# A change to a kernel

A Trainium2 kernel in raw Bass. Each change is traced through the code before it is run; then its result is given, and at the end why.

## The inputs

From the reference program:

~~~python
kernel_name = 'mk_cond_seq_d4_seqx_r2_5f41d9'
~~~

The reference program's inputs, by name, type and shape:

~~~text
x: float32 [2, 2048, 512]
cond_2048: float32 [2, 1024]
mask_BxS_ff1: float32 [2, 2048]
mask_BxS_ik0: int32 [2, 2048]
mask_BxSx1_fk1: float32 [2, 2048, 1]
L0_cond_ln_g: float32 [512]
L0_cond_ln_b: float32 [512]
L0_cond_ada_w: float32 [1536, 1024]
L0_cond_ada_b: float32 [1536]
L0_cond_in_proj_w: float32 [2048, 512]
L0_cond_conv_w: float32 [1024, 4]
L0_cond_conv_b: float32 [1024]
L0_cond_x_proj_w: float32 [96, 1024]
L0_cond_dt_proj_w: float32 [1024, 64]
L0_cond_dt_proj_b: float32 [1024]
L0_cond_A_log: float32 [1024, 16]
L0_cond_D_param: float32 [1024]
L0_cond_out_proj_w: float32 [512, 1024]
L1_cond_norm_w: float32 [512]
L1_cond_norm_b: float32 [512]
L1_cond_q_w: float32 [512, 512]
L1_cond_q_b: float32 [512]
L1_cond_k_w: float32 [512, 512]
L1_cond_k_b: float32 [512]
L1_cond_v_w: float32 [512, 512]
L1_cond_v_b: float32 [512]
L1_cond_emb_w: float32 [1024, 1024]
L1_cond_emb_b: float32 [1024]
L1_cond_sb_norm_w: float32 [512]
L1_cond_sb_norm_b: float32 [512]
L1_cond_out_w: float32 [512, 512]
L1_cond_out_b: float32 [512]
L2_cond_norm_scale: float32 [512]
L2_cond_norm_bias: float32 [512]
L2_cond_Wq: float32 [512, 512]
L2_cond_bq: float32 [512]
L2_cond_Wk: float32 [512, 512]
L2_cond_bk: float32 [512]
L2_cond_Wv: float32 [512, 512]
L2_cond_bv: float32 [512]
L2_cond_film_emb_W: float32 [1024, 1024]
L2_cond_film_emb_b: float32 [1024]
L2_cond_film_norm_scale: float32 [512]
L2_cond_film_norm_bias: float32 [512]
L2_cond_film_out_W: float32 [512, 512]
L2_cond_film_out_b: float32 [512]
L3_cond_ln_w: float32 [512]
L3_cond_ln_b: float32 [512]
L3_cond_Wq: float32 [512, 512]
L3_cond_bq: float32 [512]
L3_cond_Wk: float32 [512, 512]
L3_cond_bk: float32 [512]
L3_cond_Wv: float32 [512, 512]
L3_cond_bv: float32 [512]
L3_cond_W_emb: float32 [1024, 1024]
L3_cond_b_emb: float32 [1024]
L3_cond_ln2_w: float32 [512]
L3_cond_ln2_b: float32 [512]
L3_cond_W_out: float32 [512, 512]
L3_cond_b_out: float32 [512]
~~~

## The kernel

This version passes the check below. Parts that the changes do not touch are left out, as marked.

~~~python
from contextlib import ExitStack
import concourse.bass as bass
from concourse import mybir
F32 = mybir.dt.float32
F32R = mybir.dt.float32r
I32 = mybir.dt.int32
ACT = mybir.ActivationFunctionType
ALU = mybir.AluOpType
AX = mybir.AxisListType
P = 128
NB = 2
S = 2048
D = 512
KD = D // P
CH = 512
# ... lines 16 to 28 left out
        self.engine, self.sem, self.base, self.per, self.n = engine, sem, base, per, 0
# ... lines 30 to 38 left out
class Room:
# ... lines 40 to 42 left out
    def sb(self, name, shape, dt=F32):
        return self.ctx.enter_context(self.nc.sbuf_tensor(f"{self.stage}_{name}", shape, dt))
    def ps(self, name, shape, dt=F32):
        return self.ctx.enter_context(self.nc.psum_tensor(f"{self.stage}_{name}", shape, dt))
# ... lines 47 to 61 left out
def column(cols, name, first=0, count=None):
    at = 0
# ... lines 64 to 69 left out
    return bass.AP(tensor=vec.tensor, offset=vec.offset, ap=[[0, parts], [1, vec.shape[0]]])
# ... lines 71 to 81 left out
        self.keep, self.layer, self.w = keep, layer, w
        self.ps_row = banks[0:2]
        self.ps = banks[2][:, 0:2 * KD * NB].rearrange("p (t b) -> p t b", b=NB)
        self.row = r.sb(f"film{layer}_row", [NB, 2 * D])
# ... lines 86 to 93 left out
    for half in range(2):
# ... lines 95 to 101 left out
        mm = nc.tensor.transpose(f.ps[:, t, :], f.row[:, t * P:(t + 1) * P], f.keep["ident"][0:NB, 0:NB])
    mm.then_inc(f.made, 1)
def film_dve(nc, dve, f):
    _, bias, norm_w, norm_b = FILMS[f.layer]
    cols, col = f.keep["cols"], f.keep["film"][:, f.layer]
    on_batches = lambda v: v.unsqueeze(2).to_broadcast([P, KD, NB])
    for half in range(2):
# ... lines 109 to 111 left out
    for part in range(2):
        slot = part if f.layer else 1 - part
# ... lines 114 to 166 left out
def stage_mamba(nc, a, keep, out):
    with ExitStack() as ctx:
# ... lines 169 to 173 left out
        SLOTS = 3
        OUT_STEPS = [1, 4, 8, 11, 15, 18, 22, 25]
# ... lines 176 to 187 left out
        cols = keep["cols"]
# ... lines 189 to 218 left out
        bank = [r.ps(f"bank{i}", [P, CH]) for i in range(8)]
        ident, gate, neg_half = keep["ident"], keep["gate"], keep["neg_half"]
# ... lines 221 to 270 left out
        def _(pool):
# ... lines 272 to 278 left out
            def chunk(b, c, first, more):
                it = b * NC_B + c
                for i in range(CG):
# ... lines 282 to 284 left out
                    nc.gpsimd.tensor_tensor(hc[:, i % SLOTS, :, :], h[:, i % SLOTS, :, :],
                                            bc[:, N + g * G:N + (g + 1) * G, :], ALU.mult).then_inc(s["hc_done"], 1)
# ... lines 287 to 294 left out
        def _(act):
# ... lines 296 to 298 left out
            nc.scalar.activation(a_neg[:, :, :], a_log, ACT.Exp).then_inc(s["setup_done"], 1)
            act.wait_ge(s["setup_done"], 1)
            nc.scalar.activation(a_neg[:, :, :], a_neg[:, :, :], ACT.Copy, scale=-1.0).then_inc(s["setup_done"], 1)
            for half in range(2):
                nc.scalar.activation(pick[half * BC_ROWS:(half + 1) * BC_ROWS, :], ident[0:BC_ROWS, 0:BC_ROWS],
                                     ACT.Copy).then_inc(s["setup_done"], 1)
# ... lines 305 to 309 left out
            def start(b):
                act.wait_ge(s["turned"], b * NC_B * KD)
                for i, v in enumerate((fa, fb)):
                    nc.scalar.activation(film[:, i, :].unsqueeze(2), v[:, :, bass.ds(b, 1)], ACT.Copy).then_inc(s["film_set"], 1)
# ... lines 314 to 316 left out
            def chunk(b, c, first, more):
                it = b * NC_B + c
                own = Chain(act, s["own_act"], it, 2 * CT)
                for e in range(CT + 1):
                    if e < CT:
# ... lines 322 to 324 left out
                        nc.scalar.activation(x_ext[:, e % 2, CONV - 1:], bank[e % 4][:, :], ACT.Copy).then_inc(s["ext_copied"], 1)
# ... lines 326 to 331 left out
                nc.scalar.activation(dt_r[:, :], bank[6][0:RANK, :], ACT.Copy).then_inc(s["part_a_done"], 1)
                nc.scalar.activation(bc_parts[0:BC_ROWS, :], bank[6][RANK:RANK + BC_ROWS, :], ACT.Copy).then_inc(s["part_a_done"], 1)
# ... lines 334 to 348 left out
                for n in range(0, BC_ROWS, 2):
                    act.wait_ge(s["bc_mm"], it * BC_ROWS + n + 1)
                    nc.scalar.activation(bc[:, n, :], bank[n % 4][:, :], ACT.Copy).then_inc(s["bc_act_done"], 1)
                for i in range(CG):
# ... lines 353 to 355 left out
                    act.wait_ge(s["h_done"], it * CG + max(i - SLOTS + 1, 0))
                    for j in range(G):
                        n = g * G + j
                        last = nc.scalar.activation(da[i % SLOTS][:, j, :], dt[:, ct % 2, :], ACT.Exp, scale=a_neg[:, ct, n:n + 1])
                    last.then_inc(s["da_done"], 1)
# ... lines 361 to 373 left out
        def _(dve):
# ... lines 375 to 388 left out
            def add_residual(b, it, t):
                dve.wait_ge(s["out_mm"], it * TT + t + 1)
                nc.vector.tensor_tensor(bank[t][:, :], bank[t][:, :], gate[:, bass.ds(b, 1), :].rearrange("p a d -> p (a d)"),
                                        ALU.mult).then_inc(s["out_gated"], 1)
# ... lines 393 to 395 left out
            def normalise(it):
                dve.wait_ge(s["rstd_done"], it + 1)
                for t in range(TT):
                    last = nc.vector.tensor_scalar(x_in[:, t, :], x_in[:, t, :], mv[:, t, 0:1], rstd[:, t:t + 1],
                                                   ALU.subtract, ALU.mult)
                last.then_inc(s["x_normed"], 1)
# ... lines 402 to 406 left out
            def chunk(b, c, first, more):
# ... lines 408 to 410 left out
                for e in range(CT):
# ... lines 412 to 421 left out
                    for j in range(1, CONV):
                        own.wait()
                        last = nc.vector.scalar_tensor_tensor(out=conv[:, w, :], in0=x_ext[:, w, j:j + CH],
# ... lines 425 to 428 left out
                    last.then_inc(s["conv_done"], 1)
                dve.wait_ge(s["part_a_done"], it * 2 + 2)
                nc.vector.tensor_tensor(bc_parts[BC_ROWS:2 * BC_ROWS, :], bank[6][RANK:RANK + BC_ROWS, :],
                                        bc_parts[0:BC_ROWS, :].bitcast(F32), ALU.subtract).then_inc(s["part_b_done"], 1)
# ... lines 433 to 445 left out
                def drive(i):
# ... lines 447 to 453 left out
                    dve.wait_ge(s["hc_done"], it * CG + max(i - SLOTS + 1, 0))
                    if i >= SLOTS:
                        dve.wait_ge(own.sem, saved[i - SLOTS])
# ... lines 457 to 469 left out
                for i in range(CG):
# ... lines 471 to 478 left out
                    for j in range(G):
                        last = nc.vector.tensor_tensor_scan(h[:, i % SLOTS, j, :], da[i % SLOTS][:, j, :], h[:, i % SLOTS, j, :],
                                                            state[:, ct, g * G + j:g * G + j + 1], ALU.mult, ALU.add)
                    last.then_inc(s["h_done"], 1)
# ... lines 483 to 500 left out
        def _(pe):
# ... lines 502 to 521 left out
            def chunk(b, c, first, more):
# ... lines 523 to 545 left out
                for n in range(BC_ROWS):
                    if n >= 4:
                        done = s["bc_dve_done"] if n % 2 else s["bc_act_done"]
                        pe.wait_ge(done, it * N + n // 2 - 1)
                    nc.tensor.matmul(bank[n % 4][:, :], pick[:, n:n + 1].to_broadcast([2 * BC_ROWS, P]), bc_parts[:, :],
                                     start=True, stop=True).then_inc(s["bc_mm"], 1)
                for i in range(CG):
# ... lines 553 to 563 left out
                    if i in OUT_STEPS and not first:
                        t, half = divmod(OUT_STEPS.index(i), 2)
                        if t == 0 and half == 0:
                            pe.wait_ge(s["bc_act_done"], (it + 1) * N)
                            pe.wait_ge(s["bc_dve_done"], (it + 1) * N)
                        project_back(it - 1, t, half)
                    if i in Z_STEPS:
                        e = Z_STEPS.index(i)
                        if e == 0:
                            pe.wait_ge(s["wz_in"], (it + 1) * 16)
                            if first:
                                pe.wait_ge(s["bc_act_done"], (it + 1) * N)
                                pe.wait_ge(s["bc_dve_done"], (it + 1) * N)
                        if e < 2 and not first:
                            pe.wait_ge(s["out_done"], it * TT - TT + e + 1)
                        elif e >= 2:
# ... lines 580 to 596 left out
class Norm:
    def __init__(self, r, keep, banks=None):
# ... lines 599 to 604 left out
        self.bank = banks or [r.ps(f"norm_bank{i}", [P, CH]) for i in range(4)]
        self.ident, self.neg_half = keep["ident"], keep["neg_half"]
# ... lines 607 to 609 left out
def norm_load(sp, m, rows, it):
    sp.wait_ge(m.transposed, it * KD)
    sp.dma_start(m.x[:, :, :], rows[bass.ds(it * CH, CH), :].rearrange("(t p) d -> p t d", p=P)).then_inc(m.x_loaded, 16)
def norm_dve(nc, dve, m, own, it, src):
    for t in range(TT):
        last = nc.vector.bn_stats(m.stats[:, t, :], src(t))
    own.inc(last)
    own.wait()
    nc.vector.memset(m.var_eps[:, :], 0.0)
    for t in range(TT):
        last = nc.vector.bn_aggr(m.mv[:, t, :], m.stats[:, t, :])
    own.inc(last)
# ... lines 622 to 625 left out
    for t in range(TT):
        last = nc.vector.tensor_scalar(m.x[:, t, :], src(t), m.mv[:, t, 0:1], m.rstd[:, t:t + 1],
                                       ALU.subtract, ALU.mult)
    last.then_inc(m.x_normed, 1)
# ... lines 630 to 632 left out
def norm_pe(nc, pe, m, it, bank=None, read=None):
    pe.wait_ge(m.x_normed, it + 1)
    pe.wait_ge(m.turned, it * KD)
    for k in range(KD):
        if read:
            pe.wait_ge(*read(k))
        for t in range(TT):
            mm = nc.tensor.transpose((bank or m.bank)[k][:, t * P:(t + 1) * P], m.x[:, t, k * P:(k + 1) * P], m.ident[:, :])
        mm.then_inc(m.transposed, 1)
def norm_act(nc, act, m, it, func, scale, bias, bank=None):
# ... lines 643 to 645 left out
def take_film(nc, act, m, batch_film, film, b, film_set):
    act.wait_ge(m.turned, b * NC_B * KD)
    for i, v in enumerate(film):
        nc.scalar.activation(batch_film[:, i, :].unsqueeze(2), v[:, :, bass.ds(b, 1)], ACT.Copy).then_inc(film_set, 1)
# ... lines 650 to 656 left out
DH1 = D // H1
QT = S // P
NT = NB * QT
def stage_qkv(nc, a, keep, src, parts, mask_parts, v, spare):
    with ExitStack() as ctx:
# ... lines 662 to 671 left out
        bank = [r.ps(f"bank{i}", [P, CH]) for i in range(4)]
        w_in = [r.sem(f"w_in_{n}") for n in "qkv"]
        names = "small_in mask_done mask_stored v_mm v_biased v_done qk_mm full_done first_done second_done own_dve"
        s = {n: r.sem(n) for n in names.split()}
        stored = [r.sem(f"stored{i}") for i in range(2)]
        cols = keep["cols"]
        g, bvec = column(cols, "L1_cond_norm_w"), column(cols, "L1_cond_norm_b")
        qk_bias = [column(cols, "L1_cond_q_b"), column(cols, "L1_cond_k_b")]
# ... lines 680 to 682 left out
        films = [Film(r, keep, i + 1, spare[:, i * (QT // 2):(i + 1) * (QT // 2), :],
# ... lines 684 to 697 left out
        def _(pool):
            def chunk(it, c, more):
                for i in range(NQ):
                    which, mt = divmod(i, KD)
                    pool.wait_ge(s["second_done"], it * NQ + i + 1)
                    pool.dma_start(parts[which, :, mt * P:(mt + 1) * P, bass.ds(it * CH, CH)].rearrange("a p s -> p a s"),
# ... lines 704 to 709 left out
        def _(pe):
            def chunk(it, c, more):
# ... lines 712 to 719 left out
                for i in range(NQ):
                    which, mt = divmod(i, KD)
# ... lines 722 to 737 left out
        def _(act):
# ... lines 739 to 747 left out
            nc.scalar.activation(mrow_parts[:, 0, :], mrow[:, :], ACT.Copy).then_inc(s["mask_done"], 1)
# ... lines 749 to 751 left out
            with act.Fori(0, NB) as b:
                def chunk(it, c, more):
                    for t in range(TT):
                        act.wait_ge(s["v_biased"], it * TT + t + 1)
                        nc.scalar.activation(v[:, bass.ds(c * TT + t, 1), bass.ds(b * D, D)].rearrange("p a d -> p (a d)"),
                                             vb[:, t % 2, :], ACT.Copy,
                                             scale=mask[:, bass.ds(it * TT + t, 1)]).then_inc(s["v_done"], 1)
                    for i in range(NQ):
                        which, mt = divmod(i, KD)
# ... lines 761 to 766 left out
                        nc.scalar.activation(pair[:, i % 2, 0, :], full[:, i % 2, :], ACT.Copy).then_inc(s["first_done"], 1)
                    if more:
                        norm(it + 1)
                each_chunk(act, b, norm, chunk)
        @block.vector
        def _(dve):
            dve.wait_ge(s["small_in"], 48)
            nc.vector.tensor_scalar(mrow[:, :], mrow[:, :], 1e6, -1e6, ALU.mult, ALU.add).then_inc(s["mask_done"], 1)
            dve.wait_ge(s["mask_done"], 2)
            nc.vector.tensor_tensor(mrow_parts[:, 1, :], mrow[:, :], mrow_parts[:, 0, :].bitcast(F32), ALU.subtract).then_inc(s["mask_done"], 1)
            def norm(it):
                own = Chain(dve, s["own_dve"], it, DVE_NORM)
                dve.wait_ge(m.x_loaded, (it + 1) * 16)
                norm_dve(nc, dve, m, own, it, lambda t: m.x[:, t, :])
                own.end()
            def chunk(it, c, more):
                for t in range(TT):
                    dve.wait_ge(s["v_mm"], it * TT + t + 1)
                    dve.wait_ge(s["v_done"], it * TT + max(t - 1, 0))
                    nc.vector.tensor_tensor(vb[:, t % 2, :], bank[t % 2][:, :], v_b[:, :], ALU.add).then_inc(s["v_biased"], 1)
                for i in range(NQ):
                    dve.wait_ge(s["first_done"], it * NQ + i + 1)
                    nc.vector.tensor_tensor(pair[:, i % 2, 1, :], full[:, i % 2, :], pair[:, i % 2, 0, :].bitcast(F32),
                                            ALU.subtract).then_inc(s["second_done"], 1)
                    if i == NORM_AT and more:
                        norm(it + 1)
            with dve.Fori(0, NB) as b:
                each_chunk(dve, b, norm, chunk)
            for film in films:
                film_dve(nc, dve, film)
def stage_attention(nc, a, keep, parts, mask_parts, max_rows, v, y):
# ... lines 798 to 832 stand in the diff
            f = h * DH1
            at = bass.ds(b * S, S)
            part = lambda which, p: parts[which, p, bass.ds(f, DH1), at]
            sp.dma_start(k_st[slot][0:DH1, :].bitcast(F32), part(1, 0)).then_inc(s["stack_in"], 16)
            sp.dma_start(k_st[slot][DH1:2 * DH1, :].bitcast(F32), part(1, 1)).then_inc(s["stack_in"], 16)
            sp.dma_start(k_st[slot][2 * DH1:3 * DH1, :].bitcast(F32), part(1, 0)).then_inc(s["stack_in"], 16)
            sp.dma_start(k_st[slot][3 * DH1:3 * DH1 + 2, :].bitcast(F32), mask_parts[:, at]).then_inc(s["stack_in"], 16)
            sp.dma_start(q_st[slot][0:DH1, :].bitcast(F32), part(0, 0)).then_inc(s["stack_in"], 16)
            sp.dma_start(q_st[slot][DH1:2 * DH1, :].bitcast(F32), part(0, 0)).then_inc(s["stack_in"], 16)
            sp.dma_start(q_st[slot][2 * DH1:3 * DH1, :].bitcast(F32), part(0, 1)).then_inc(s["stack_in"], 16)
        NSTACK = 7
        def each_head(engine, head):
            head(0, 0, True, False)
            with engine.Fori(0, HEADS // 2 - 1) as i:
                head(2 * i + 1, 1, False, False)
                head(2 * i + 2, 0, False, False)
# ... lines 849 to 856 stand in the diff
                for slot in range(2):
                    hd = b * H1 + 2 * hp + slot
                    sp.wait_ge(s["stack_free"], hd + 2)
                    load_stacks(sp, b, 2 * hp + slot, slot)
                    sp.wait_ge(s["m_second"], hd + 1)
                    sp.dma_start(max_rows[slot].rearrange("a (q j) -> q a j", j=P), m_parts[:, :, :].bitcast(F32)).then_inc(s["m_stored"], 16)
                    sp.wait_ge(s["m_stored"], (hd + 1) * 16)
# ... lines 864 to 903 stand in the diff
                                 k_st[slot][0:ROWS_MAX, kc * CH:(kc + 1) * CH], start=True, stop=True).then_inc(s["max_mm"], 1)
            def turn_max(hd):
                pe.wait_ge(s["m_done"], hd + 1)
                nc.tensor.transpose(ps_max[0][0:QT, 0:P], m_all[:, :], keep["ident"][:, :]).then_inc(s["m_turned"], 1)
            def score_mm(hd, slot, st):
# ... lines 909 to 915 stand in the diff
                                          q_st[slot][0:ROWS, q0:q0 + CH], start=True, stop=True)
# ... lines 917 to 945 stand in the diff
                    if st + 1 < STEPS:
                        score_mm(hd, slot, st + 1)
# ... lines 948 to 979 stand in the diff
        def _(act):
            def first_part(hd):
                act.wait_ge(s["m_turned"], hd + 1)
                act.wait_ge(s["m_stored"], hd * 16)
                nc.scalar.activation(m_parts[:, 0, :], ps_max[0][0:QT, 0:P], ACT.Copy, scale=-1.0).then_inc(s["m_first"], 1)
# ... lines 985 to 1004 stand in the diff
        def _(dve):
            def reduce(hd, i):
                qt, kc = divmod(i, S // CH)
                dve.wait_ge(s["max_mm"], hd * NMAX + i + 1)
                nc.vector.tensor_reduce(mx[:, qt, kc:kc + 1], ps_max[i % 2][:, :], AX.X, ALU.max).then_inc(s["max_red"], 1)
            def all_max(hd):
                dve.wait_ge(s["max_red"], (hd + 1) * NMAX)
                dve.wait_ge(s["m_turned"], hd)
                nc.vector.tensor_reduce(m_all[:, :], mx[:, :, :], AX.X, ALU.max).then_inc(s["m_done"], 1)
            def second_part(hd):
                dve.wait_ge(s["m_first"], hd + 1)
# ... lines 1016 to 1052 stand in the diff
                    if NMAX - 1 in tiles:
# ... lines 1054 to 1064 stand in the diff
                nc.vector.memset(k_st[t][3 * DH1:ROWS, :].bitcast(F32), 1.0).then_inc(s["stack_free"], 1)
            for i in range(NMAX):
                reduce(0, i)
            all_max(0)
            second_part(0)
            each_head(dve, head)
def stage_out(nc, a, keep, film, w_name, b_name, y, src, out):
    with ExitStack() as ctx:
        r = Room(nc, ctx, f"out{film}")
        m = Norm(r, keep)
        w = r.sb("w", [P, KD, D])
        bias = r.sb("bias", [P, D])
        x_res = r.sb("x_res", [P, 4, D])
        bank = [r.ps(f"bank{i}", [P, CH]) for i in range(4)]
        batch_film = r.sb("batch_film", [P, 2, KD])
        names = "weights_in residual_in film_set o_mm biased out_done stored own_dve"
        s = {n: r.sem(n) for n in names.split()}
        fa, fb = keep["film"][:, film, 0], keep["film"][:, film, 1]
        film_3 = Film(r, keep, 3, r.sb("film3_w", [P, KC, 2 * D])[:, :, :], bank)
        block = ctx.enter_context(nc.Block())
        @block.sync
        def _(sp):
            sp.dma_start(w[:, :, :], a[w_name].rearrange("(k p) n -> p k n", p=P)).then_inc(s["weights_in"], 16)
            sp.dma_start(bias[:, :], row_on_all(a[b_name])).then_inc(s["weights_in"], 16)
            film_load(sp, film_3, a)
            with sp.Fori(0, NCH) as it:
                sp.wait_ge(s["stored"], it * 16 * TT)
                sp.dma_start(x_res[:, :, :], src[bass.ds(it * CH, CH), :].rearrange("(t p) d -> p t d", p=P)).then_inc(s["residual_in"], 16)
                for t in range(TT):
                    sp.wait_ge(s["out_done"], it * TT + t + 1)
                    sp.dma_start(out[bass.ds(it * CH + t * P, P), :], x_res[:, t, :]).then_inc(s["stored"], 16)
            sp.wait_ge(s["stored"], NCH * TT * 16)
# ... lines 1097 to 1101 left out
        def _(pe):
            pe.wait_ge(s["weights_in"], 32)
            def chunk(it, c, more):
                pe.wait_ge(m.turned, (it + 1) * KD)
                for t in range(TT):
# ... lines 1107 to 1110 left out
                    mm.then_inc(s["o_mm"], 1)
# ... lines 1112 to 1118 left out
        def _(act):
            with act.Fori(0, NB) as b:
                take_film(nc, act, m, batch_film, (fa, fb), b, s["film_set"])
                def norm(it):
                    act.wait_ge(s["o_mm"], it * TT)
# ... lines 1124 to 1126 left out
        def _(dve):
            dve.wait_ge(s["weights_in"], 32)
            with dve.Fori(0, NB) as b:
                def norm(it, c):
                    own = Chain(dve, s["own_dve"], it, DVE_NORM)
                    norm_dve(nc, dve, m, own, it, lambda t: y[:, bass.ds(c * TT + t, 1), bass.ds(b * D, D)].rearrange("p a d -> p (a d)"))
                    own.end()
                def chunk(it, c, more):
                    for t in range(TT):
                        dve.wait_ge(s["o_mm"], it * TT + t + 1)
# ... lines 1137 to 1144 left out
def stage_linear(nc, a, keep, layer, heads, names_of, int_mask, over_v, src, out):
    with ExitStack() as ctx:
        r = Room(nc, ctx, f"lin{layer}")
        dh = D // heads
        ident = keep["ident"]
        tb = [r.ps(f"turn_bank{i}", [P, CH]) for i in range(4)]
        mb = [r.ps(f"mm_bank{i}", [P, CH]) for i in range(4)]
# ... lines 1152 to 1157 left out
        v_all = r.sb("v_all", [P, QT, D])
# ... lines 1159 to 1176 left out
        names = ("small_in blocks_set mask_set q_mm q_biased q_max q_exp q_done q_turned qt_done k_mm k_done k_reduced v_mm "
                 "v_biased v_done mask_loaded mask_made kmax_done kexp_done k_scaled k_turned kn_act kn_dve kv_mm kv_done y_mm "
                 "o_mm biased out_done residual_in stored film_set own_dve own_norm own2_dve")
        s = {n: r.sem(n) for n in names.split()}
        cols = keep["cols"]
        g, bvec, k_bias = (column(cols, names_of[n]) for n in ("norm_w", "norm_b", "bk"))
# ... lines 1183 to 1189 left out
        def _(sp):
            with sp.Fori(0, NB) as b:
                def start(it):
# ... lines 1193 to 1195 left out
                    sp.dma_start(mask_row[:, :], row_on_all(mask_flat[bass.ds(it * CH, CH)])).then_inc(s["mask_loaded"], 16)
                each_chunk(sp, b, start, lambda it, c, more: start(it + 1) if more else None)
                for c in range(NC_B):
                    it = b * NC_B + c
                    sp.wait_ge(s["stored"], it * 16)
                    sp.dma_start(x_res[:, :, :], src[bass.ds(it * CH, CH), :].rearrange("(t p) d -> p t d", p=P)).then_inc(s["residual_in"], 16)
                    sp.wait_ge(s["out_done"], (it + 1) * TT)
                    sp.dma_start(out[bass.ds(it * CH, CH), :].rearrange("(t p) d -> p t d", p=P), x_res[:, :, :]).then_inc(s["stored"], 16)
# ... lines 1204 to 1216 left out
        def _(pe):
            with pe.Fori(0, NB) as b:
# ... lines 1219 to 1221 left out
                def chunk(it, c, more):
# ... lines 1223 to 1246 left out
                    for k in range(KD):
                        pe.wait_ge(m1.turned, (it + 1) * KD + (k + 1 if more else 0))
                        for t in range(TT):
                            mm = nc.tensor.transpose(tb[k][:, t * P:(t + 1) * P], q[:, t, k * P:(k + 1) * P], ident[:, :])
# ... lines 1251 to 1254 left out
                pe.wait_ge(s["v_done"], (b + 1) * QT)
# ... lines 1256 to 1258 left out
                def turn_k(tt):
                    if tt >= 4:
                        pe.wait_ge(s["kn_dve" if tt % 2 else "kn_act"], b * (QT // 2) + tt // 2 - 1)
                    for mt in range(KD):
                        mm = nc.tensor.transpose(tb[tt % 4][:, mt * P:(mt + 1) * P], k_t[:, mt, tt * P:(tt + 1) * P], ident[:, :])
# ... lines 1264 to 1266 left out
                for tt in range(QT):
                    if tt + 2 < QT:
                        turn_k(tt + 2)
                    pe.wait_ge(s["kn_dve" if tt % 2 else "kn_act"], b * (QT // 2) + tt // 2 + 1)
                    for mt in range(KD):
                        k_part = kn[:, tt % 4, mt * P:(mt + 1) * P]
                        v_part = v_all[:, tt, mt * P:(mt + 1) * P]
                        mm = nc.tensor.matmul(mb[0][:, mt * P:(mt + 1) * P], v_part if over_v else k_part,
                                              k_part if over_v else v_part, start=(tt == 0 and mt == 0),
                                              stop=(tt == QT - 1), skip_group_check=True)
# ... lines 1277 to 1287 left out
                for c in range(NC_B):
# ... lines 1289 to 1293 left out
                    for t in range(TT):
# ... lines 1295 to 1297 left out
                        mm.then_inc(s["o_mm"], 1)
        @block.scalar
        def _(act):
# ... lines 1301 to 1306 left out
            with act.Fori(0, NB) as b:
# ... lines 1308 to 1310 left out
                def chunk(it, c, more):
                    act.wait_ge(s["q_max"], it + 1)
                    nc.scalar.activation(q[:, :, :], q[:, :, :], ACT.Exp).then_inc(s["q_exp"], 1)
                    act.wait_ge(s["kv_mm"], b * QT)
                    for t in range(TT):
                        act.wait_ge(s["v_biased"], it * TT + t + 1)
                        nc.scalar.activation(v_all[:, bass.ds(c * TT + t, 1), :].rearrange("p a d -> p (a d)"), vb[:, t % 2, :], ACT.Copy,
                                             scale=mask_col[:, bass.ds(it * TT + t, 1)]).then_inc(s["v_done"], 1)
                    if more:
                        norm(it + 1)
                    for k in range(KD):
                        act.wait_ge(s["q_turned"], it * KD + k + 1)
                        nc.scalar.activation(q_t[:, k, bass.ds(c * CH, CH)], tb[k][:, :], ACT.Copy).then_inc(s["qt_done"], 1)
# ... lines 1324 to 1328 left out
                for tt in range(0, QT, 2):
                    act.wait_ge(s["k_turned"], b * QT + tt + 1)
                    if tt >= 4:
                        act.wait_ge(s["kv_mm"], b * QT + tt - 3)
                    nc.scalar.activation(kn[:, tt % 4, :], tb[tt % 4][:, :], ACT.Copy).then_inc(s["kn_act"], 1)
                take_film(nc, act, m2, batch_film, (fa, fb), b, s["film_set"])
                for c in range(NC_B):
                    it = b * NC_B + c
                    act.wait_ge(s["o_mm"], it * TT)
# ... lines 1338 to 1340 left out
        def _(dve):
# ... lines 1342 to 1347 left out
            with dve.Fori(0, NB) as b:
# ... lines 1349 to 1353 left out
                def chunk(it, c, more):
# ... lines 1355 to 1357 left out
                    if int_mask:
                        nc.vector.tensor_scalar(mask_add[:, :], mask_row[:, :], 1.0, -3.0e38, ALU.is_equal, ALU.mult).then_inc(s["mask_made"], 1)
                    else:
                        nc.vector.tensor_scalar(mask_add[:, :], mask_row[:, :], 1e6, -1e6, ALU.mult, ALU.add).then_inc(s["mask_made"], 1)
# ... lines 1362 to 1370 left out
                    nc.vector.tensor_tensor(heads_view, heads_view, wide(q_red), ALU.subtract).then_inc(s["q_max"], 1)
                    for t in range(TT):
# ... lines 1373 to 1375 left out
                        if t == 1:
# ... lines 1377 to 1381 left out
                            nc.vector.tensor_tensor(heads_view, heads_view, wide(q_den), ALU.mult).then_inc(s["q_done"], 1)
# ... lines 1383 to 1389 left out
                    for mt in range(KD):
                        dve.wait_ge(s["k_done"], it * KD + mt + 1)
                        nc.vector.tensor_reduce(k_maxes[:, mt, bass.ds(c, 1)], k_t[:, mt, bass.ds(c * CH, CH)], AX.X, ALU.max).then_inc(s["k_reduced"], 1)
# ... lines 1393 to 1399 left out
                nc.vector.tensor_scalar(k_max[:, :], k_max[:, :], -1.0, None, ALU.mult).then_inc(s["kmax_done"], 1)
# ... lines 1401 to 1403 left out
                for mt in range(KD if over_v else 0):
                    nc.vector.tensor_scalar(k_t[:, mt, :], k_t[:, mt, :], k_rec[:, mt:mt + 1], None, ALU.mult).then_inc(s["k_scaled"], 1)
                for tt in range(1, QT, 2):
                    dve.wait_ge(s["k_turned"], b * QT + tt + 1)
                    if tt >= 4:
                        dve.wait_ge(s["kv_mm"], b * QT + tt - 3)
                    nc.vector.tensor_copy(kn[:, tt % 4, :], tb[tt % 4][:, :]).then_inc(s["kn_dve"], 1)
                dve.wait_ge(s["kv_mm"], (b + 1) * QT)
                own.wait()
                for mt in range(KD):
                    nc.vector.scalar_tensor_tensor(out=kv[:, mt, :], in0=mb[0][:, mt * P:(mt + 1) * P],
                                                   scalar=1.0 if over_v else k_rec[:, mt:mt + 1],
                                                   in1=blocks[:, :], op0=ALU.mult, op1=ALU.mult).then_inc(s["kv_done"], 1)
# ... lines 1417 to 1421 left out
                for c in range(NC_B):
# ... lines 1423 to 1425 left out
                    for t in range(TT):
                        dve.wait_ge(s["o_mm"], it * TT + t + 1)
# ... lines 1428 to 1439 left out
        def sb(name, shape):
            return ctx.enter_context(nc.sbuf_tensor(name, shape, F32))
        def dram(name, shape):
            return nc.dram_tensor(name, shape, F32, kind="Internal").ap()
        keep = {"cols": sb("cols", [P, NCOLS]),
                "film": sb("film", [P, NB * 2, 2, KD, NB]),
                "silu": sb("silu", [P, KC, NB]),
                "gate": sb("gate", [P, NB, D]),
                "ident": sb("ident", [P, P]),
                "neg_half": sb("neg_half", [P, TT])}
# ... lines 1450 to 1493 left out
~~~

## The check

Each version is built for the chip and then run in the instruction-level simulator with its race detector on. The run must end, and the outputs must be finite and agree with the reference within bounds. A version can fail by a data race, a semaphore race, a deadlock, NaN or inf, wrong values, a read of memory that it has not written, or a refusal by the build. The simulator fills memory that was never written with NaN and refuses most reads of bytes that still belong to an earlier tile.

## Change 1, to the kernel above

~~~diff
--- before.py
+++ after.py
@@ -798,35 +798,33 @@
     with ExitStack() as ctx:
         r = Room(nc, ctx, "attn")
         ROWS_MAX, ROWS = 3 * DH1 + 2, 3 * DH1 + 4
-        VW = 2 * DH1 + 1
+        VW = DH1 + 1
         HALF = S // 2
         STEPS = 2 * QT
         NMAX = QT * (S // CH)
-        FIRST_MAX, MAX_STEPS = 3, 25
-        TURN_MAX, TURN_0 = 28, 30
+        FIRST_MAX, MAX_STEPS = 5, 22
+        TURN_MAX = 28
+        COPY_O, TURN_O, READ_O = 1, 2, 3
         BUILD_V = 4
         HEADS = NB * H1
         JT = HALF // P
-        SLOTS = 3
-        DVE_COLS = 448
+        SLOTS = 4
+        COL = 64
         q_st = [r.sb(f"q_stack{i}", [ROWS, S], F32R) for i in range(2)]
         k_st = [r.sb(f"k_stack{i}", [ROWS, S], F32R) for i in range(2)]
         prob = [r.sb(f"prob{i}", [P, HALF]) for i in range(SLOTS)]
-        prob_a = [r.sb(f"prob_a{i}", [P, HALF], F32R) for i in range(2)]
-        prob_b = [r.sb(f"prob_b{i}", [P, HALF], F32R) for i in range(2)]
         mx = r.sb("mx", [P, QT, S // CH])
         m_all = r.sb("m_all", [P, QT])
         m_parts = r.sb("m_parts", [QT, 2, P], F32R)
         rden = r.sb("rden", [P, JT, 1])
-        v_h = [r.sb(f"v_h{i}", [P, QT, VW], F32R) for i in range(2)]
-        fold = r.sb("fold", [VW, DH1 + 1])
-        o_t = r.sb("o_t", [VW, HALF])
+        v_h = [r.sb(f"v_h{i}", [P, QT, VW]) for i in range(2)]
+        o_t = [r.sb(f"o_t{i}", [P, CH]) for i in range(2)]
         ps_max = [r.ps(f"ps_max{i}", [P, CH]) for i in range(2)]
         ps_s = [r.ps(f"ps_s{i}", [P, HALF]) for i in range(2)]
-        ps_o = r.ps("ps_o", [P, HALF])
-        o_nat = ps_max[1][:, 0:JT * (DH1 + 1)].rearrange("p (j e) -> p j e", e=DH1 + 1)
-        names = ("stack_free stack_in max_in max_mm max_red m_done m_turned m_first m_second m_stored s_mm a_done "
-                 "b_done_pool b_done_dve o_mm o_copied o_turned o_read v_first v_copied fold_set own_dve")
+        ps_o = [r.ps(f"ps_o{i}", [P, CH]) for i in range(2)]
+        o_nat = [t[:, 0:JT * VW].rearrange("p (j e) -> p j e", e=VW) for t in ps_o]
+        names = ("stack_free stack_in max_in max_mm max_red m_done m_turned m_first m_second m_stored s_mm exp_done "
+                 "o_mm o_copied o_turned o_read v_copied own_dve")
         s = {n: r.sem(n) for n in names.split()}
         block = ctx.enter_context(nc.Block())
         def load_stacks(sp, b, h, slot):
@@ -849,8 +847,8 @@
             head(HEADS - 1, 1, False, True)
         def max_tiles(st):
             return [i for i in range(NMAX) if FIRST_MAX + i * MAX_STEPS // NMAX == st]
-        def slot_free(hd, st):
-            return hd * STEPS + (st - SLOTS + 1 if st >= SLOTS else min(st, 1) - 1)
+        def some(count):
+            return not isinstance(count, int) or count > 0
         @block.sync
         def _(sp):
             with sp.Fori(0, NB) as b, sp.Fori(0, H1 // 2) as hp:
@@ -864,40 +862,22 @@
                     sp.dma_start(q_st[slot][3 * DH1 + 2:ROWS, :].bitcast(F32), max_rows[slot]).then_inc(s["max_in"], 16)
         @block.gpsimd
         def _(pool):
-            def first_v(hd, slot):
-                nc.gpsimd.tensor_copy(v_h[slot][:, :, 0:DH1], v[:, :, bass.ds(hd * DH1, DH1)]).then_inc(s["v_first"], 1)
-            def second_v(hd, slot):
-                nc.gpsimd.tensor_tensor(v_h[slot][:, :, DH1:2 * DH1], v[:, :, bass.ds(hd * DH1, DH1)], v_h[slot][:, :, 0:DH1].bitcast(F32),
-                                        ALU.subtract).then_inc(s["v_copied"], 1)
+            def take_v(hd, slot):
+                nc.gpsimd.tensor_copy(v_h[slot][:, :, 0:DH1], v[:, :, bass.ds(hd * DH1, DH1)]).then_inc(s["v_copied"], 1)
             def head(hd, slot, first, last):
-                for st in range(STEPS):
-                    if st == BUILD_V and not last:
-                        pool.wait_ge(s["o_mm"], hd * STEPS)
-                        first_v(hd + 1, 1 - slot)
-                        pool.wait_ge(s["v_first"], hd + 2)
-                    pool.wait_ge(s["a_done"], hd * STEPS + st + 1)
-                    if not (first and st < 2):
-                        pool.wait_ge(s["o_mm"], hd * STEPS + st - 1)
-                    nc.gpsimd.tensor_tensor(prob_b[st % 2][:, CH:], prob[st % SLOTS][:, CH:],
-                                            prob_a[st % 2][:, CH:].bitcast(F32), ALU.subtract).then_inc(s["b_done_pool"], 1)
-                    nc.gpsimd.tensor_tensor(prob_b[st % 2][:, DVE_COLS:CH], prob[st % SLOTS][:, DVE_COLS:CH],
-                                            prob_a[st % 2][:, DVE_COLS:CH].bitcast(F32), ALU.subtract).then_inc(s["b_done_pool"], 1)
-                    if st == BUILD_V and not last:
-                        second_v(hd + 1, 1 - slot)
+                if not last:
+                    pool.wait_ge(s["o_mm"], hd * STEPS)
+                    take_v(hd + 1, 1 - slot)
             for slot in range(2):
-                nc.gpsimd.memset(v_h[slot][:, :, 2 * DH1:VW].bitcast(F32), 1.0)
-            first_v(0, 0)
-            pool.wait_ge(s["v_first"], 1)
-            second_v(0, 0)
+                nc.gpsimd.memset(v_h[slot][:, :, DH1:VW], 1.0)
+            take_v(0, 0)
             each_head(pool, head)
         @block.tensor
         def _(pe):
-            def max_mm(hd, slot, i, first=False):
+            def max_mm(hd, slot, i):
                 if i == 0:
                     pe.wait_ge(s["stack_in"], (hd + 1) * NSTACK * 16)
                     pe.wait_ge(s["m_second"], hd)
-                    if not first:
-                        pe.wait_ge(s["o_read"], (hd - 1) * 2)
                 pe.wait_ge(s["max_red"], hd * NMAX + max(i - 1, 0))
                 qt, kc = divmod(i, S // CH)
                 nc.tensor.matmul(ps_max[i % 2][:, :], q_st[slot][0:ROWS_MAX, qt * P:(qt + 1) * P],
@@ -909,7 +889,7 @@
                 half, kt = divmod(st, QT)
                 if st == 0:
                     pe.wait_ge(s["max_in"], (hd + 1) * 16)
-                pe.wait_ge(s["a_done"], hd * STEPS + max(st - 1, 0))
+                pe.wait_ge(s["exp_done"], hd * STEPS + max(st - 1, 0))
                 for c in range(2):
                     q0 = half * HALF + c * CH
                     mm = nc.tensor.matmul(ps_s[st % 2][:, c * CH:(c + 1) * CH], k_st[slot][0:ROWS, kt * P:(kt + 1) * P],
@@ -917,29 +897,23 @@
                     if st == 0 and c == 0:
                         mm.then_inc(s["stack_free"], 1)
                 mm.then_inc(s["s_mm"], 1)
-            def pv_mm(hd, slot, st, c):
+            def pv_mm(hd, slot, st):
                 half, kt = divmod(st, QT)
-                if st == 0 and c == 0:
+                if st == 0:
                     pe.wait_ge(s["v_copied"], hd + 1)
-                if kt == 0:
-                    pe.wait_ge(s["o_copied"], hd * 4 + (c + 1 if half else 0))
-                pe.wait_ge(s["a_done"], hd * STEPS + st + 1)
-                cols = slice(c * CH, (c + 1) * CH)
-                nc.tensor.matmul(ps_o[0:VW, cols], v_h[slot][:, kt, :], prob_a[st % 2][:, cols], start=(kt == 0), stop=False)
-            def pv_rest(hd, slot, st, c):
-                half, kt = divmod(st, QT)
-                cols = slice(c * CH, (c + 1) * CH)
-                pe.wait_ge(s["b_done_pool"], (hd * STEPS + st) * 2 + (1 if c else 2))
-                if not c:
-                    pe.wait_ge(s["b_done_dve"], hd * STEPS + st + 1)
-                mm = nc.tensor.matmul(ps_o[0:VW, cols], v_h[slot][:, kt, :], prob_b[st % 2][:, cols],
-                                      start=False, stop=(kt == QT - 1))
-                if not c:
-                    mm.then_inc(s["o_mm"], 1)
-            def turn_o(done):
+                if kt == 0 and some(hd * 2 + half - 1):
+                    pe.wait_ge(s["o_read"], hd * 2 + half - 1)
+                pe.wait_ge(s["exp_done"], hd * STEPS + st + 1)
+                for c in range(2):
+                    mm = nc.tensor.matmul(ps_o[half][c * COL:c * COL + VW, :], v_h[slot][:, kt, :],
+                                          prob[st % SLOTS][:, c * CH:(c + 1) * CH], start=(kt == 0), stop=(kt == QT - 1))
+                mm.then_inc(s["o_mm"], 1)
+            def turn_o(done, half):
                 pe.wait_ge(s["o_copied"], (done + 1) * 2)
                 for j in range(JT):
-                    mm = nc.tensor.matmul(o_nat[:, j, :], o_t[:, j * P:(j + 1) * P], fold[:, :], start=True, stop=True)
+                    c, part = divmod(j, CH // P)
+                    at = slice(c * COL, c * COL + VW)
+                    mm = nc.tensor.transpose(o_nat[half][:, j, :], o_t[half][at, part * P:(part + 1) * P], keep["ident"][at, at])
                 mm.then_inc(s["o_turned"], 1)
             def head(hd, slot, first, last):
                 for st in range(STEPS):
@@ -948,32 +922,26 @@
                     elif not last:
                         score_mm(hd + 1, 1 - slot, 0)
                     tiles = [] if last else max_tiles(st)
-                    if st == 2 and not first:
-                        turn_o(hd * 2 - 1)
-                    before = (hd, slot, st - 1) if st else (hd - 1, 1 - slot, STEPS - 1)
-                    for j in range(4):
-                        if j < 3:
-                            for i in tiles[j:j + 1]:
-                                max_mm(hd + 1, 1 - slot, i)
-                        if st or not first:
-                            if j < 2:
-                                pv_mm(*before, j)
-                            else:
-                                pv_rest(*before, 3 - j)
+                    for i in tiles[:2]:
+                        max_mm(hd + 1, 1 - slot, i)
+                    if st:
+                        pv_mm(hd, slot, st - 1)
+                    elif not first:
+                        pv_mm(hd - 1, 1 - slot, STEPS - 1)
+                    for i in tiles[2:]:
+                        max_mm(hd + 1, 1 - slot, i)
+                    if st == TURN_O and not first:
+                        turn_o(hd * 2 - 1, 1)
+                    if st == QT + TURN_O:
+                        turn_o(hd * 2, 0)
                     if st == TURN_MAX and not last:
                         turn_max(hd + 1)
-                    if st == TURN_0:
-                        turn_o(hd * 2)
                 if last:
-                    for c in range(2):
-                        pv_mm(hd, slot, STEPS - 1, c)
-                    for c in (1, 0):
-                        pv_rest(hd, slot, STEPS - 1, c)
-                    turn_o(hd * 2 + 1)
+                    pv_mm(hd, slot, STEPS - 1)
+                    turn_o(hd * 2 + 1, 1)
             for i in range(NMAX):
-                max_mm(0, 0, i, True)
+                max_mm(0, 0, i)
             turn_max(0)
-            pe.wait_ge(s["fold_set"], 1)
             score_mm(0, 0, 0)
             each_head(pe, head)
         @block.scalar
@@ -985,20 +953,11 @@
             def head(hd, slot, first, last):
                 for st in range(STEPS):
                     act.wait_ge(s["s_mm"], hd * STEPS + st + 1)
-                    if not (first and st < SLOTS):
-                        act.wait_ge(s["b_done_pool"], slot_free(hd, st) * 2)
-                        act.wait_ge(s["b_done_dve"], slot_free(hd, st))
-                    nc.scalar.activation(prob[st % SLOTS][:, :], ps_s[st % 2][:, :], ACT.Exp)
-                    if not (first and st < 2):
-                        act.wait_ge(s["o_mm"], hd * STEPS + st - 1)
-                    nc.scalar.activation(prob_a[st % 2][:, :], ps_s[st % 2][:, :], ACT.Exp).then_inc(s["a_done"], 1)
+                    if some(hd * STEPS + st - SLOTS + 1):
+                        act.wait_ge(s["o_mm"], hd * STEPS + st - SLOTS + 1)
+                    nc.scalar.activation(prob[st % SLOTS][:, :], ps_s[st % 2][:, :], ACT.Exp).then_inc(s["exp_done"], 1)
                     if st == TURN_MAX and not last:
                         first_part(hd + 1)
-            ident = keep["ident"]
-            nc.scalar.activation(fold[0:DH1, 0:DH1], ident[0:DH1, 0:DH1], ACT.Copy)
-            nc.scalar.activation(fold[DH1:2 * DH1, 0:DH1], ident[DH1:2 * DH1, DH1:2 * DH1], ACT.Copy)
-            nc.scalar.activation(fold[0:2 * DH1, DH1:DH1 + 1], ident[0:2 * DH1, 2 * DH1:VW], ACT.Copy)
-            nc.scalar.activation(fold[2 * DH1:VW, :], ident[2 * DH1:VW, DH1:2 * DH1 + 1], ACT.Copy).then_inc(s["fold_set"], 1)
             first_part(0)
             each_head(act, head)
         @block.vector
@@ -1016,37 +975,30 @@
                 nc.vector.scalar_tensor_tensor(out=m_parts[:, 1, :], in0=ps_max[0][0:QT, 0:P], scalar=-1.0,
                                                in1=m_parts[:, 0, :].bitcast(F32), op0=ALU.mult, op1=ALU.subtract
                                                ).then_inc(s["m_second"], 1)
-            def copy_o(steps_done, done):
-                dve.wait_ge(s["o_mm"], steps_done)
-                if not (isinstance(done, int) and done == 0):
-                    dve.wait_ge(s["o_turned"], done)
+            def copy_o(done, half):
+                dve.wait_ge(s["o_mm"], (done + 1) * QT)
+                if some(done - 1):
+                    dve.wait_ge(s["o_turned"], done - 1)
                 for c in range(2):
-                    nc.vector.tensor_copy(o_t[:, c * CH:(c + 1) * CH], ps_o[0:VW, c * CH:(c + 1) * CH]).then_inc(s["o_copied"], 1)
+                    at = slice(c * COL, c * COL + VW)
+                    nc.vector.tensor_copy(o_t[half][at, :], ps_o[half][at, :]).then_inc(s["o_copied"], 1)
             def normalise(hd, half, done):
                 dve.wait_ge(s["o_turned"], done + 1)
                 dve.wait_ge(s["o_read"], done)
-                nc.vector.reciprocal(rden[:, :, :], o_nat[:, :, DH1:DH1 + 1]).then_inc(s["own_dve"], 1)
+                nc.vector.reciprocal(rden[:, :, :], o_nat[half][:, :, DH1:VW]).then_inc(s["own_dve"], 1)
                 dve.wait_ge(s["own_dve"], done + 1)
-                nc.vector.tensor_tensor(y[:, half * JT:(half + 1) * JT, bass.ds(hd * DH1, DH1)], o_nat[:, :, 0:DH1],
+                nc.vector.tensor_tensor(y[:, half * JT:(half + 1) * JT, bass.ds(hd * DH1, DH1)], o_nat[half][:, :, 0:DH1],
                                         rden[:, :, :].to_broadcast([P, JT, DH1]), ALU.mult).then_inc(s["o_read"], 1)
-            def what_is_left(hd, st):
-                dve.wait_ge(s["a_done"], hd * STEPS + st + 1)
-                if not (isinstance(hd, int) and hd == 0 and st < 2):
-                    dve.wait_ge(s["o_mm"], hd * STEPS + st - 1)
-                nc.vector.tensor_tensor(prob_b[st % 2][:, 0:DVE_COLS], prob[st % SLOTS][:, 0:DVE_COLS],
-                                        prob_a[st % 2][:, 0:DVE_COLS].bitcast(F32), ALU.subtract).then_inc(s["b_done_dve"], 1)
             def head(hd, slot, first, last):
                 for st in range(STEPS):
-                    if st:
-                        what_is_left(hd, st - 1)
-                    elif not first:
-                        what_is_left(hd - 1, STEPS - 1)
-                    if st == 1 and not first:
-                        copy_o(hd * STEPS, hd * 2 - 1)
-                    if st == 2 and not first:
+                    if st == COPY_O and not first:
+                        copy_o(hd * 2 - 1, 1)
+                    if st == READ_O and not first:
                         normalise(hd - 1, 1, hd * 2 - 1)
-                    if st == QT + 1:
-                        copy_o(hd * STEPS + QT, hd * 2)
+                    if st == QT + COPY_O:
+                        copy_o(hd * 2, 0)
+                    if st == QT + READ_O:
+                        normalise(hd, 0, hd * 2)
                     tiles = [] if last else max_tiles(st)
                     for i in tiles:
                         reduce(hd + 1, i)
@@ -1054,11 +1006,8 @@
                         all_max(hd + 1)
                     if st == TURN_MAX and not last:
                         second_part(hd + 1)
-                    if st == TURN_0 + 1:
-                        normalise(hd, 0, hd * 2)
                 if last:
-                    what_is_left(hd, STEPS - 1)
-                    copy_o(HEADS * STEPS, hd * 2 + 1)
+                    copy_o(hd * 2 + 1, 1)
                     normalise(hd, 1, hd * 2 + 1)
             for t in range(2):
                 nc.vector.memset(q_st[t][3 * DH1:ROWS, :].bitcast(F32), 1.0)
~~~

### Trace

1. The hunks in order.
- Hunk 1: `VW = DH1 + 1`, `SLOTS = 4`, `COL = 64`, new step constants. `prob_a`, `prob_b` and `fold` are removed. `v_h` becomes F32, `o_t` two [P, CH] tiles, `ps_o` two banks, and `o_nat` a view of each `ps_o`. `exp_done` replaces `a_done`.
- Hunk 2: `slot_free` is replaced by `some`.
- Hunk 3: Pool only copies V (`take_v`, `v_copied`). `max_mm` loses its `o_read` wait.
- Hunk 4: `score_mm` waits on `exp_done`.
- Hunk 5: `pv_mm` writes two partition ranges of `ps_o[half]`. `turn_o` becomes transposes into `o_nat[half]`.
- Hunk 6: one Exp per step, guarded by `o_mm`.
- Hunks 7 and 8: `copy_o` and `normalise` take `half` and are placed anew.

2. Constants. `QT = 16`, `STEPS = 32`, `HALF = 1024`, `JT = 8`, `NMAX = 64`. `H1` is left out, so `DH1` is only bounded. `ROWS = 3 * DH1 + 4 <= 128` gives `DH1 <= 41`, and `DH1 = 512 // H1` with stack slices at multiples of `DH1` points to 32. Then `VW = 33`, `ROWS = 100`, `HEADS = 32`.

3. PSUM space and operands. The banks are 2 (`ps_max`) + 4 (`ps_s`) + 2 (`ps_o`) = 8, as before. `o_nat` takes 8 × 33 = 264 of 512 columns. SBUF shrinks: one more `prob` (4 KiB) against four removed 4 KiB tiles. The PV matmul has F32 for both `v_h` and `prob`, K = 128, M = 33, N = 512. Its outputs are partitions 0:33 and 64:97, and both starts are legal tile positions. Pool touches SBUF only. `copy_o` moves `at` to the same `at`.

4. Two accumulation groups in one bank: do they clear each other's bits? The Trainium skill, "PSUM — Partial Sum Buffer", states that the first matmul clears bits on the quadrants it writes. With c = 0 these are quadrants 0 and 1, and with c = 1 quadrants 2 and 3 (64..96). They are disjoint. Every new group starts with `start=(kt == 0)`, so bits left by the transposes are cleared.

5. `max_tiles`: step = 5 + i·22//64, from 5 (i = 0..2) to 26 (i = 62, 63), at most 3 tiles per step. `tiles[:2]` and `tiles[2:]` cover all of them, and `all_max` falls at step 26, before `TURN_MAX = 28`. The removed `o_read` wait guarded `o_nat` inside `ps_max[1]`, which no longer holds it. `m_second >= hd` still guards `ps_max[0]`.

6. `prob` slots, with global step g = hd·32 + st. ACT writes slot st % 4 after `o_mm >= g - 3`, meaning PV of g − 4 is complete, the last reader of that slot. 32 % 4 = 0, so the slots continue across heads. For g ≤ 3 in head 0 `some` skips the wait, and the slot is unused then. `pv_mm` waits for `exp_done >= g + 1`. `score_mm` at st ≥ 1 waits for `exp_done >= g - 1`, the reader of the same `ps_s`. At st = 0 it waits for g, which is stricter; that Exp needs PV of g − 5, issued earlier.

7. `v_h`. `take_v(hd + 1)` waits for `o_mm >= hd * 32`, the last PV of head hd − 1, which is the slot's reader. PV waits for `v_copied >= hd + 1`. The ones column of both slots is set by memsets on Pool ahead of `take_v(0, 0)`, on columns disjoint from the copy. That copy's increment is the only thing PE waits on, with no increment on the memsets. This is a same-queue reliance, in which each core owns the same partitions in both instructions.

8. The life of `ps_o[half]`, with done d = hd·2 + half.
- PV group d waits for `o_read >= d - 1`, the normalise of d − 2, the previous user of the bank. For d = 0 and 1 the wait is skipped and the bank is unused.
- `copy_o` waits for `o_mm >= (d + 1) * 16`, which is 16 for d = 0 and 1024 for d = 63, the total.
- It also waits for `o_turned >= d - 1`, which frees `o_t[half]`.
- `turn_o` waits for `o_copied >= (d + 1) * 2`, so both reads of the bank are finished.
- `normalise` waits for `o_turned >= d + 1`.
Each cross-engine handover of the bank has a wait.

9. Is there a deadlock? PE at st = 1 issues `pv_mm(hd, 0)`, needing the normalise of half 0 of head hd − 1, done at DVE step 19 of that head. PE at st = 17 needs `o_read >= hd * 2`, from DVE step 3. `turn_o` at PE step 2 needs `copy_o` at DVE step 1, whose `o_mm >= hd * 32` comes from PE step 0. At step 18 PE first issues `max_mm` for i = 38, 39 and 40, needing `max_red` up to hd·64 + 39, that is the reduce of i = 38, at DVE step 18. DVE step 17 (`copy_o`) needs PV 15, issued at PE step 16, so that is met. DVE step 19 needs the turn at PE step 18, which by then depends only on DVE step 18. No cycle forms.

10. The values of `turn_o`. Block j = c·4 + part covers queries half·1024 + c·512 + part·128, which matches `y[:, half * JT + j]`. `ident[64:97, 64:97]` is an identity on the same partitions as `o_t[half][64:97]`. All rows read were written by `copy_o`. Column `DH1` is the sum of probabilities. The split into parts is replaced by plain fp32, which loses no precision.

11. Neighbours on PE inside `turn_o`. Do the eight transposes conflict with one another?
- For j = 0..3, `at = 0:33`, so the operands start at partition 0 and use row tile 0.
- For j = 4..7, `at = 64:97`, so the operands start at partition 64 and use row tile 64.
- The Trainium skill, "TensorE: Matmul & The Clock Gate", takes the row position from the operands' start partition. It says matmuls in distinct row groups run concurrently, although they complete in order.
- All eight write `o_nat[half][:, j, :]`, which is partitions 0:128 of one bank. j = 3 writes columns 99:132 and j = 4 writes columns 132:165, in the same quadrants.
- The loop holds no wait between j = 3 and j = 4. The only increment, `mm.then_inc(s["o_turned"], 1)`, follows j = 7.
The PSUM page states that different row tiles cannot access one bank at the same time and that software must synchronise them. It records error 1004 at four or more fp32 columns, and here there are 33. The old `turn_o` read `o_t` from partition 0 for every j, so this pair is new. It is an unordered bank conflict, first issued at head 0, step 18, `turn_o(0, 0)`.

12. Weighing. The counts, slots and values in steps 4 to 10 close. A refusal by the build of a transpose at partition 64 or of an output spanning 64:97 is not indicated by the tile-position rule. The one open fault is step 11. The unordered pair j = 3 and j = 4 is in the instruction stream on every schedule and in every head. The remaining doubt is whether the race detector models two TensorE row tiles on one bank; the Trainium skill does not say. If it does not, the values are right and the version passes. The forecast is a PSUM bank conflict at the first `turn_o`.

Verdict before the run: it fails with a data race (chance of passing: 35 in 100).

### Result

The version failed with a data race.

~~~text
PsumBankConflict: PSUM bank conflict (core 0): PE WRITE(attn_ps_o0) and the earlier PE WRITE(attn_ps_o0) both use PSUM bank 6, partitions 0-31, and nothing orders them: the earlier instruction is PE instruction #3090 and engine PE is only synchronized with PE instructions through #3082. PSUM collision: two Tensor Engine matmuls from different row tiles (stationary operands at SBUF partitions 0 and 64, tiling mode 64x128) write the same PSUM bank quadrant (partitions 0-127 and 0-127) without ordering. The PE array runs different row tiles of one tiling mode concurrently; on trn2 this is NRT error 1004 (PSUM_COLLISION) at 4 or more fp32 columns per matmul and silently wrong sums at 1-2 columns.
Prior Instruction I-10707 :  PE Matmult out=[dt.float32@attn_ps_o0_set+99:[[512, 128], [1, 33]]] in=[dt.float32@ident_set:[[128, 33], [1, 33]], dt.float32@attn_o_t0_set+384:[[512, 33], [1, 128]]] start_tensor_calc=True stop_tensor_calc=True is_transpose=True tile_size=(64, 128) tile_position=(0, 0) 
Current Instruction I-10708 :  PE Matmult out=[dt.float32@attn_ps_o0_set+132:[[512, 128], [1, 33]]] in=[dt.float32@ident_set+8256:[[128, 33], [1, 33]], dt.float32@attn_o_t0_set+32768:[[512, 33], [1, 128]]] start_tensor_calc=True stop_tensor_calc=True is_transpose=True tile_size=(64, 128) tile_position=(64, 0) 
~~~

## Trying a fix

Step 11 found this fault: I-10707 is j = 3 (column 99, ident partition 0) and I-10708 is j = 4 (column 132, partition 64), both on bank 6. A repair needs a completion wait between them; with eight banks taken, a separate bank is unavailable.

~~~diff
--- before.py
+++ after.py
@@ -825,5 +825,5 @@
         o_nat = [t[:, 0:JT * VW].rearrange("p (j e) -> p j e", e=VW) for t in ps_o]
         names = ("stack_free stack_in max_in max_mm max_red m_done m_turned m_first m_second m_stored s_mm exp_done "
-                 "o_mm o_copied o_turned o_read v_copied own_dve")
+                 "o_mm o_copied o_low o_turned o_read v_copied own_dve")
         s = {n: r.sem(n) for n in names.split()}
         block = ctx.enter_context(nc.Block())
@@ -913,6 +913,10 @@
                 for j in range(JT):
                     c, part = divmod(j, CH // P)
+                    if j == CH // P:
+                        pe.wait_ge(s["o_low"], done + 1)
                     at = slice(c * COL, c * COL + VW)
                     mm = nc.tensor.transpose(o_nat[half][:, j, :], o_t[half][at, part * P:(part + 1) * P], keep["ident"][at, at])
+                    if j == CH // P - 1:
+                        mm.then_inc(s["o_low"], 1)
                 mm.then_inc(s["o_turned"], 1)
             def head(hd, slot, first, last):
~~~

The increment on j = 3 completes before PE issues j = 4, and j = 0 to 2 precede it in one row tile. Turns run with done = 0, 1, 2 and on, one increment each, so done + 1 is exact. The wait depends only on an earlier PE instruction, so it adds no cycle. Later transposes or heads could hide a second fault, but the traced counts close. Chance of passing: 87 in 100.

The patched version passed the check.

The run confirms that a completion wait between j = 3 and j = 4 clears the conflict and that `done + 1` counts correctly through all heads; the patched version was not run on a chip. The patch cures the fault with one wait per turn and orders nothing beyond that boundary. It gives up the overlap of the two row tiles there and keeps the change whole. No other printed place needs the same mend. The try's words "A repair needs a completion wait" and "a separate bank is unavailable" are too strict. The old code kept `o_nat` in `ps_max[1]` behind an `o_read` wait, with its turns outside the steps of the max tiles, so the blocks of one row tile could go there with such a wait restored and the turns placed so again, and operands read from one common row tile would also avoid the conflict.

## Why change 1 failed

The rule comes from the Trainium skill, "PSUM — Partial Sum Buffer": different row tiles cannot use one bank at once, and software must order them. The old `turn_o` read `o_t[:, j * P:(j + 1) * P]` from partition 0 every time, so its matmuls shared one row position. A chip would be harmed: that page records error 1004 at four or more fp32 columns, and each transpose writes 33.

The trace in hindsight. Step 11 decided it, with the right cause and pair. Two slips do not touch the verdict. Step 1 misnumbers the end of the diff, which has nine hunks: hunk 6 is the reordered `head` of PE, which step 1 leaves out, the single Exp is in hunk 7, and `copy_o` and `normalise` are in hunks 8 and 9. Step 9 gives hd·64 + 39 for a call made as `max_mm(hd + 1, 1 - slot, i)`, so the count is (hd + 1)·64 + 39; the reduce it names, i = 38, is right.

Step 2 inferred `DH1` = 32 with `H1` left out; the message's `[1, 33]` confirms `VW` = 33. Step 12's doubts are settled: the detector does report two row tiles on one bank, and the build accepted the transpose at partition 64. The bank is that of half 0, likely in the first `turn_o(0, 0)`; the message names no head. Step 7's Pool memsets without an increment stand unchanged in the patched version, which settles nothing about the chip. The patched version's pass shows no second fault behind the first.

To carry over. When a change makes TensorE matmuls or transposes read operands from different start partitions, list each one's row tile and output bank quadrants. Writes from two row tiles of one tiling mode into one bank quadrant need an order between them, by a wait or an explicit drain there or one already in the code; otherwise give them separate banks or a common row tile.
